# A change to a kernel

A Trainium2 kernel in raw Bass. Each change is traced through the code before it is run; then its result is given, and at the end why.

## The inputs

From the reference program:

~~~python
kernel_name = 'mk_flamingo_gated_d1_seqx_r8_ee8ec2'
~~~

The reference program's inputs, by name, type and shape:

~~~text
x: float32 [32, 128, 128]
ctx_1024: float32 [32, 128, 128]
g_xattn: float32 [1]
g_ffn: float32 [1]
L0_xattn_Wqkv: float32 [128, 384]
L0_xattn_bqkv: float32 [384]
L0_xattn_Wqkv_aux: float32 [128, 384]
L0_xattn_bqkv_aux: float32 [384]
L0_xattn_Wo: float32 [128, 128]
L0_xattn_bo: float32 [128]
L0_xattn_g: float32 [16]
L0_ffn_gate_w: float32 [64, 128]
L0_ffn_gate_bias: float32 [64]
L0_ffn_We_gate: float32 [64, 128, 64]
L0_ffn_We_up: float32 [64, 128, 64]
L0_ffn_We_down: float32 [64, 64, 128]
L0_ffn_Ws_gate: float32 [128, 64]
L0_ffn_Ws_up: float32 [128, 64]
L0_ffn_Ws_down: float32 [64, 128]
~~~

## The kernel

This version passes the check below. Parts that the changes do not touch are left out, as marked.

~~~python
from contextlib import ExitStack
import concourse.bass as bass
from concourse import mybir
F32 = mybir.dt.float32
F32R = mybir.dt.float32r
BF16 = mybir.dt.bfloat16
FP16 = mybir.dt.float16
ALU = mybir.AluOpType
ACT = mybir.ActivationFunctionType
AXX = mybir.AxisListType.X
P = 128
H, DH = 16, 8
PART = 3
Q_AT = (1, 2, 0)
K_AT = (0, 1, 2)
ROWS_S = 6 * DH
SHIFT = 60
PARTS_AT = (0, 68)
SCORE_ROWS = ((0, ROWS_S), (64, 68 + ROWS_S))
SHIFTED_ROWS = ((0, 64), (64, 68 + ROWS_S))
# ... lines 21 to 29 left out
NG, TG, TK = 8, 4, 8
ROUTE_SCALE = 2.5
LOW, MARK, LOWER, HIGH = -3.0e38, -3.2e38, -3.4e38, 3.0e38
class Map:
    def __init__(self, nc, base, end):
        self.nc, self.at, self.end = nc, base, end
    def __call__(self, name, shape, dt):
        size = {F32: 4, F32R: 4, BF16: 2, FP16: 2}[dt]
        for n in shape[1:]:
            size *= n
        t = self.nc.alloc_sbuf_tensor_at(name, shape, dt, offset=self.at)
        self.at += (size + 31) // 32 * 32
        assert self.at <= self.end, (name, self.at, self.end)
        return t
def wait(eng, sem, value):
    if isinstance(value, int) and value <= 0:
        return
    eng.wait_ge(sem, value)
def wait_tick(nc, sem, value, tick):
    wait(nc.vector, sem, value)
    if not isinstance(value, int):
        nc.vector.tensor_copy(tick[0:1, 1:2], tick[0:1, 0:1])
def build(nc, x, ctx, g_xattn, g_ffn, Wqkv, bqkv, Wqkv_aux, bqkv_aux, Wo, bo, g_head,
          gate_w, gate_bias, We_gate, We_up, We_down, Ws_gate, Ws_up, Ws_down, out):
    NB = x.shape[0]
    CH = 2
    TC = CH * P
    base = (nc.sbuf_base + 63) // 64 * 64
    end = nc.sbuf_usable_end
# ... lines 59 to 64 stand in the diff
        names = {}
        def sem(name):
            names[name] = ctx_.enter_context(nc.semaphore(name))
            return names[name]
        keep = Map(nc, base, end)
        ident = keep("ident", [P, P], F32)
        tick = keep("tick", [P, 2], F32)
        ident_bf = keep("ident_bf", [P, P], BF16)
        tg_x = keep("tg_x", [P, 1], F32)
        tg_f = keep("tg_f", [P, 1], F32)
        gw_in = keep("gw_in", [E, P], F32)
        gbias = keep("gbias", [P, E], F32)
        xld = keep("xld", [P, 4, P], F32)
        g_in, xl_in = sem("gate_loaded"), sem("x2_loaded_for_norm")
        NEX = E + 2
        NP = NEX // 2
        W_BYTES = 3 * NP * P * 4
        lo_base = (end - W_BYTES) // 32 * 32
        hi_base = lo_base - W_BYTES
        w_raw = Map(nc, lo_base, end)("weights_raw", [P, 3, NP, P], F32)
        w_lo = Map(nc, lo_base, end)("weights_lo", [P, 3, NP, P], F32R)
        w_hi = Map(nc, hi_base, lo_base)("weights_hi", [P, NP, 3, P], F32R)
        w_in = [sem(f"{n}_weights_loaded") for n in ("expert", "shared", "last_expert")]
        cw_in = [sem(f"cwb_loaded{i}") for i in range(2)]
        GP = 3
        w_zero = sem("w_zero")
        x2_st = [sem(f"x2_stored{i}") for i in range(2)]
        xhi0 = keep("xhi0", [P, 4 * P], F32R)
        xlo0 = keep("xlo0", [P, 4 * P], F32R)
        gwT = keep("gwT", [P, E], F32)
        wts_d = nc.dram_tensor("wts_scratch", (NB // 4, NEX, 4 * P), F32, kind="Internal").ap()
        cw_base = keep.at
        cw_end = cw_base + 2 * GP * 4 * P * 4
        m_cwb = Map(nc, cw_base, cw_end)
        cwb = [m_cwb(f"cwb{i}", [P, GP, 4 * P], F32) for i in range(2)]
        v = dict(locals())
        with ExitStack() as stage:
            attention(nc, stage, sem, Map(nc, cw_end, hi_base), Map(nc, cw_base, cw_end), psum, v)
        with ExitStack() as stage:
# ... lines 104 to 109 stand in the diff
    NEX, NP, gwT, wts_d, cw_in, cwb, GP = (v[n] for n in ("NEX", "NP", "gwT", "wts_d", "cw_in", "cwb", "GP"))
    xhi, xlo = v["xhi0"], v["xlo0"]
    NB, CH, TC = v["NB"], v["CH"], v["TC"]
    gw_in, gbias, xld, g_in, xl_in = v["gw_in"], v["gbias"], v["xld"], v["g_in"], v["xl_in"]
    NC = NB // CH
    BODY = 2 * CH
    LOOPS = NB // BODY
    NST = 3
    NX = 6
    HALF = P // 2
    HH = H // 2
    x2 = [m(f"x2_{i}", [P, CH, P], F32) for i in range(2)]
    late = NC - 3
    stack_q, stack_k = [], []
    for i in range(NST):
        if i == late % NST:
            late_base = m.at
        stack_q.append(m(f"stack_q{i}", [P, HH, CH, P], BF16))
        stack_k.append(m(f"stack_k{i}", [P, HH, CH, 2, P], BF16))
        if i == late % NST:
            m_late = Map(nc, late_base, m.at)
    kones = m("kones", [P, 4], BF16)
    xin = [m(f"xin{i}", [P, CH, P], F32) for i in range(NX)]
    cin = [m(f"cin{i}", [P, CH, P], F32) for i in range(2)]
    stats = m("stats", [P, CH, 6], F32)
    mv = m("mv", [P, CH, 2], F32)
    var = m("var", [P, CH], F32)
    rstd = m("rstd", [P, CH], F32)
    mhalf = m("mhalf", [P, CH], F32)
    xn = m("xn", [P, CH, P], F32)
    xcT = [m(f"xcT{i}", [P, 2, TC], F32) for i in range(2)]
    full_q = m_cw("full_q", [P, CH, P], F32)
    full_k = m_cw("full_k", [P, CH, 2, P], F32)
    parts_q = [m_cw(f"parts_q{i}", [P, PART, CH * P], BF16) for i in range(2)]
    parts_k = [m_cw(f"parts_k{i}", [P, PART, 2 * CH * P], BF16) for i in range(2)]
    rest = m("rest", [P, TC], F32)
    V = [m(f"V{i}", [P, 2, CH, H, VW], F32) for i in range(2)]
    prob = [m(f"prob{i}", [P, HPU * P], F32) for i in range(RP)]
    mx = [m(f"mx{i}", [P, 4, HH], F32) for i in range(2)]
    nmax = m("nmax", [P, 8, 2, HH], BF16)
    nmaxT = m("nmaxT", [4 * H, P], BF16)
    osb = m("osb", [P, 4, P], F32)
    rden = m("rden", [P, H, 2], F32)
    att = m("att", [P, 2, 2, H // 2, DH], F32)
# ... lines 154 to 166 left out
    scale = float(DH) ** -0.5
# ... lines 168 to 174 left out
    f_var, f_negm, f_rstd, f_shift, f_mhalf, f_wsum = (m(f"f_{n}", [P, K], F32) for n in (
        "var", "negm", "rstd", "shift", "mhalf", "wsum"))
# ... lines 177 to 185 left out
    f_best = m("f_best", [P, K, TK], F32)
    f_rep = m_late("f_rep", [P, K, E], F32)
    f_wsel, f_wnorm = f_masked, f_rep
    f_wT = m_late("f_wT", [NEX, T], F32)
    warm = m("warm", [P, 1], F32)
    s_bank, st_bank, o_bank, misc = psum[0:2], psum[2:4], psum[4:6], psum[6:8]
    GR = K * NG
    f_sig_p = s_bank[0][:, 0:K * E]
    f_sc_p = s_bank[0][:, K * E:K * E + 4 * GR].rearrange("p (g e) -> p g e", e=4)
    def spare(first, n):
        return s_bank[1][:, first * GR:(first + n) * GR].rearrange("p (g e) -> p g e", e=n)
    f_top_p, f_low_p, f_mid_b = spare(0, 2), spare(2, 2), spare(4, 2)
    f_tb_p, f_lb_p, f_top_c, f_mid_c, f_pen_p = (spare(6 + n, 1) for n in range(5))
    f_wsum_p = s_bank[1][:, 11 * GR:11 * GR + K]
    c_in, w_qkv_in, gate_in, wo_in = (sem(n) for n in ("biases_loaded", "wqkv_loaded", "gates_loaded", "wo_loaded"))
    ident_ok, ident_step = sem("ident_ready"), sem("ident_step")
    kones_ok, kones_rows = sem("ones_ready"), sem("kones_rows_ready")
    v_zero = sem("v_cleared")
    tanh_ok = sem("tanh_ready")
    cstep_a, cstep_v = sem("const_step_act"), sem("const_step_dve")
    wo_ok, bo_mm, bo_ok = sem("wo_gated"), sem("bo_projected"), sem("bo_row_ready")
    wqk_ok = sem("wqk_reordered")
    stack_zero = sem("stacks_ready")
    x_in = [sem(f"x_in{i}") for i in range(NX)]
    stats_ok, mv_ok, var_ok, rstd_ok, xn_ok = (sem(n) for n in ("ln_stats", "ln_mv", "ln_var", "ln_rstd", "xn_ready"))
    t_mm, t_ev = sem("transposes_done"), sem("xcT_ready")
    qk_mm, ka_mm, v_mm = sem("qk_projected"), sem("ka_projected"), sem("v_projected")
    qk_ev, ka_ev, v_ev = sem("qk_copied"), sem("ka_copied"), sem("v_ready")
# ... lines 214 to 219 stand in the diff
        "max_negated", "nmax_hi", "nmax_ready", "nmax_transposed", "nmaxT_ready"))
    neg = misc[1][:, P:P + 4 * HH].rearrange("p (e h) -> p e h", h=HH)
    shift, shift_zero = sem("shift_rows_loaded"), sem("shift_rows_cleared")
    stack_clear = sem("stacks_cleared")
    st_mm, p_ok, pv_ok = sem("shifted_scores"), sem("p_ready"), sem("pv_done")
    o_ev, ot_mm, rd_ok, at_ok = sem("o_copied"), sem("o_transposed"), sem("rden_ready"), sem("att_ready")
    at_mm, at_ev, wo_mm = sem("att_transposed"), sem("attT_ready"), sem("wo_done")
    xb_ok, x2_ok = sem("xres_biased"), sem("x2_ready")
    x2_st = v["x2_st"]
    cv_hi, cv_lo = sem("weights_hi_ready"), sem("weights_lo_ready")
    fc_ok, fg_mm, fg_ev = sem("first_consts"), sem("gate_w_transposed"), sem("gate_wT_ready")
    fst_ok, fmv_ok, fvar_ok, frs_ok, fxn_ok = (sem(f"first_{n}") for n in ("stats", "mv", "var", "rstd", "xn"))
    fxt_mm, fhi_ok, fxT_ok, flo_ok = (sem(f"first_{n}") for n in ("x2_transposed", "xhi", "xT", "xlo"))
    flg_mm, fe_ok, fs_ok, frt, frd_ok, frw_ok, fwt_mm = (sem(f"first_{n}") for n in (
        "logits", "exponentials", "sigmoids", "route_step", "route_denominators", "route_weights", "weights_turned"))
    warm_ok = sem("silu_table_warm")
    fwt_ev, fwt_st = sem("first_wT_ready"), sem("first_wT_stored")
    x_v = x.rearrange("(n k) t d -> n t k d", k=CH)
# ... lines 238 to 243 stand in the diff
    FIRST_E = E // LOOPS
    LAST_E = E - FIRST_E - EACH_E * (LOOPS - 3)
    wts_v = wts_d.rearrange("c (p two) t -> c two p t", two=2)
    x2_four = x2d.rearrange("(c k) t d -> c t k d", k=K)
    SPLIT_FROM, EACH_C = LOOPS - 4, 5
    SPLIT_AT = ([(r, k, u) for r in range(SPLIT_FROM, LOOPS - 1) for k in range(BODY) for u in ((1, 4), (0, 5, 6))[k % CH]]
                + [(LOOPS - 1, 1, u) for u in (1, 4, 5)])
    assert len(SPLIT_AT) == NP
    def pair_raw(q):
        return w_raw[:, :, q, :]
    def pair_lo(q):
        return w_lo[:, :, q, :]
    def pair_hi(q):
        return w_hi[:, q, :, :]
# ... lines 258 to 263 stand in the diff
    def bias_loads(sp):
        turned = lambda a: a.rearrange("(h d a) -> d h a", d=DH, a=1)
        for i, b in enumerate((turned(v["bqkv"][0:P]), turned(v["bqkv"][P:2 * P]), turned(v["bqkv_aux"][P:2 * P]))):
            sp.dma_start(bcol[:, i:i + 1], b, allow_slow_non_contiguous=True).then_inc(c_in, 16)
    def gate_half(eng, half):
        heads = v["g_head"][half * H // 2:(half + 1) * H // 2]
        for a in range(2):
            rows = slice(a * HALF, (a + 1) * HALF)
            eng.dma_start(gc[rows, half:half + 1].rearrange("p a -> p a"),
                          heads.rearrange("(h a b) -> h a b", a=1, b=1).to_broadcast([H // 2, DH, 1])
                          ).then_inc(gate_in, 16)
            bias = (v["bqkv"], v["bqkv_aux"])[a][2 * P + half * HALF:2 * P + (half + 1) * HALF]
            eng.dma_start(bv[rows, half:half + 1], col(bias), allow_slow_non_contiguous=True).then_inc(gate_in, 16)
            eng.dma_start(wo[rows, half, :], v["Wo"][half * HALF:(half + 1) * HALF, :]).then_inc(wo_in, 16)
    @block.sync
    def _(sp):
        def load_x(n):
            wait(sp, x2_ok, CH * (n - NX + 1))
            sp.dma_start(xin[n % NX][:], x_v[n]).then_inc(x_in[n % NX], 16)
            wait(sp, t_ev, n - 1)
            sp.dma_start(cin[n % 2][:], c_v[n]).then_inc(x_in[n % NX], 16)
        def store_q(n, i):
            wait(sp, lo_ok, SPLITS * n + 1)
            dst = q_d[n].rearrange("s p c t -> p s (c t)")
            sp.dma_start(dst[:, 0:PART], parts_q[i][:]).then_inc(q_st[i], 16)
            sp.dma_start(dst[:, PART], parts_q[i][:, Q_AT[0]]).then_inc(q_st[i], 16)
        def store_k(n, i):
            wait(sp, lo_ok, SPLITS * (n + 1))
            dst = k_d[n].rearrange("s p c a t -> p s (c a t)")
            sp.dma_start(dst[:, 2:2 + PART], parts_k[i][:]).then_inc(k_st[i], 16)
            sp.dma_start(dst[:, 0:2], parts_k[i][:, 0:2]).then_inc(k_st[i], 16)
        def pairs(rows, step, half, width):
            own = rows[:, half * width:(half + 1) * width]
            return bass.AP(own.tensor, own.offset, [[2 * width, PART * DH], [step * 2 * width, 2], [1, width]])
# ... lines 298 to 314 stand in the diff
                q0 = e0 // 2
            else:
                e0, ne, done = EACH_E * g + (FIRST_E - EACH_E), EACH_E, w_in[0]
                q0 = EACH_E // 2 * g + (FIRST_E - EACH_E) // 2
            nq = ne // 2
            up = (v["We_gate"], v["We_up"])[j]
            sp.dma_start(w_raw[:, j].rearrange("p q (two f) -> p (q two) f", two=2)[:, e0:e0 + ne, :],
                         up[e0:e0 + ne].rearrange("e d f -> d e f")).then_inc(done, 16)
            down = v["We_down"].rearrange("(p two) f d -> two f p d", two=2)[j]
            sp.dma_start(w_raw[j * F:(j + 1) * F, 2, q0:q0 + nq, :], down[:, q0:q0 + nq, :]).then_inc(done, 16)
        def small_weights(j):
            if j == 0:
                sp.dma_start(gw_in[:], v["gate_w"]).then_inc(g_in, 16)
                sp.dma_start(gbias[:], one(v["gate_bias"]).to_broadcast([P, E])).then_inc(g_in, 16)
            else:
                sp.dma_start(w_raw[:, 0, NP - 1, 0:F], v["Ws_gate"]).then_inc(w_in[1], 16)
                sp.dma_start(w_raw[:, 1, NP - 1, 0:F], v["Ws_up"]).then_inc(w_in[1], 16)
                sp.dma_start(w_raw[0:F, 2, NP - 1, :], v["Ws_down"]).then_inc(w_in[1], 16)
        def store_x2(n, i):
            wait(sp, x2_ok, CH * (n + 1))
            sp.dma_start(x2_v[n], x2[i][:]).then_inc(x2_st[i], 16)
        load_x(0)
        weight_loads(sp)
        load_x(1)
        bias_loads(sp)
        gate_half(sp, 1)
# ... lines 341 to 352 stand in the diff
        sp.wait_ge(stack_zero, 2)
        sp.wait_ge(stack_clear, NST)
        load_stack_q(1)
        load_stack_k(1)
        store_q(2, 0)
        def body(g, last):
            for j in range(2):
                n, i = 2 * g + j, j
                if n == 0:
                    sp.wait_ge(w_zero, 3)
                if n + 4 < NC:
                    load_x(n + 4)
                if not last:
                    load_stack_q(n + 2)
                    store_k(n + 2, i)
                if g < LOOPS - 2:
                    expert_weights(g, j)
                elif not last and j == 0:
                    expert_weights(g, 0)
                    expert_weights(g, 1)
                if not last:
                    load_stack_k(n + 2)
                if n > 0:
                    store_x2(n - 1, 1 - j)
                if n + 3 < NC:
                    store_q(n + 3, 1 - i)
                if g == 0:
                    small_weights(j)
                if g == LOOPS - 2 and j == 0:
                    for t in range(2):
                        sp.wait_ge(x2_st[t], 16)
                    sp.dma_start(xld[:], x2_four[0]).then_inc(xl_in, 16)
        for g in range(LOOPS - 2):
            body(g, False)
        body(LOOPS - 2, False)
        body(LOOPS - 1, True)
        sp.wait_ge(fxn_ok, 2)
        sp.dma_start(xld[:], x2_four[1]).then_inc(xl_in, 16)
        sp.wait_ge(fwt_ev, 1)
        sp.dma_start(wts_d[0], f_wT[:]).then_inc(fwt_st, 16)
# ... lines 393 to 400 stand in the diff
                             wts_v[0][half][GP * gr:GP * (gr + 1)].unsqueeze(0).to_broadcast([F, GP, T])
                             ).then_inc(cw_in[gr], 16)
        store_x2(NC - 1, 1)
    @block.gpsimd
    def _(pool):
        pool.memset(ident[:], 0.0).then_inc(ident_step, 1)
        pool.wait_ge(ident_step, 1)
        pool.affine_select(out=ident[:], in_=ident[:], compare_op=ALU.not_equal, fill=1.0, base=0,
                           pattern=[[-1, P]], channel_multiplier=1).then_inc(ident_step, 1)
        pool.wait_ge(ident_step, 2)
        pool.tensor_copy(ident_bf[:], ident[:]).then_inc(ident_ok, 1)
        pool.memset(mhalf[:], -0.5).then_inc(kones_ok, 1)
        pool.memset(ones[:], 1.0).then_inc(kones_ok, 1)
        pool.memset(zero[:], 0.0).then_inc(kones_ok, 1)
        pool.wait_ge(kones_ok, 3)
        def root(n):
            wait(pool, var_ok, n + 1)
            pool.tensor_tensor(rstd[:], var[:], mhalf[:], ALU.pow).then_inc(rstd_ok, 1)
        def split(n, half, c):
            e, i = SPLITS * n + half * (c + 1), n % 2
            at = slice(0, TC) if half == 0 else slice(c * TC, (c + 1) * TC)
            src = (full_q[:].rearrange("p c t -> p (c t)"), full_k[:].rearrange("p c a t -> p (c a t)"))[half][:, at]
# ... lines 423 to 429 stand in the diff
            pool.tensor_tensor(rest[:], src, hi, ALU.subtract).then_inc(rest_ok, 1)
            wait(pool, rest_ok, e + 1)
            pool.tensor_tensor(mid, rest[:], unit, ALU.mult).then_inc(mid_ok, 1)
            wait(pool, mid_ok, e + 1)
            pool.tensor_tensor(low, rest[:], mid, ALU.subtract).then_inc(lo_ok, 1)
        def splits(n):
            split(n, 0, 0)
            split(n, 1, 0)
            if n + 1 < NC:
                root(n + 1)
            split(n, 1, 1)
        def clear_shift(b):
# ... lines 442 to 448 stand in the diff
            wait(pool, x_in[n % NX], 32 * (n // NX + 1))
            wait(pool, xn_ok, n + 1)
            pool.tensor_tensor(xin[n % NX][:], xin[n % NX][:], bo_row[:].unsqueeze(1).to_broadcast([P, CH, P]),
                               ALU.add).then_inc(xb_ok, 1)
        def clear_v(i):
            pool.memset(V[i][:], 0.0).then_inc(v_zero, 1)
            pool.wait_ge(v_zero, 3 * i + 1)
            pool.memset(V[i][:, 0, :, :, DH], 1.0).then_inc(v_zero, 1)
            pool.memset(V[i][:, 1, :, :, 2 * DH + 1], 1.0).then_inc(v_zero, 1)
        clear_v(0)
        root(0)
        pool.wait_ge(xn_ok, 1)
        root(1)
        pool.wait_ge(xn_ok, 2)
        root(2)
        pool.wait_ge(wo_ok, 4)
        pool.memset(w_raw[:, 0, NP - 1, F:P], 0.0).then_inc(w_zero, 1)
        pool.memset(w_raw[:, 1, NP - 1, F:P], 0.0).then_inc(w_zero, 1)
        pool.wait_ge(w_zero, 2)
        pool.memset(w_raw[F:P, 2, NP - 1, :], 0.0).then_inc(w_zero, 1)
        pool.wait_ge(w_zero, 3)
        clear_v(1)
        pool.memset(f_mhalf[:], -0.5).then_inc(fc_ok, 1)
        pool.wait_ge(fc_ok, 1)
        pool.memset(f_gtop[:], HIGH).then_inc(fc_ok, 1)
        pool.wait_ge(fc_ok, 2)
        splits(2)
        def first_root():
# ... lines 477 to 484 left out
        def weights_done(n):
            if n < CH * SPLIT_FROM:
                return 0
            return EACH_C * (n - CH * SPLIT_FROM) + 2 if n < NC - 2 else NP
        def body(g, left):
            for j in range(2):
                n, b = 2 * g + j, BODY * g + CH * j
                if 0 < n and b - 1 + CH * NST < NB:
                    pool.wait_ge(lo_ok, SPLITS * (n + 3))
# ... lines 494 to 497 left out
                if n == NC - 2:
# ... lines 499 to 506 left out
                if b + CH * NST < NB:
# ... lines 508 to 510 left out
                if n + 3 < NC:
# ... lines 512 to 517 left out
    def _(act):
# ... lines 519 to 528 left out
        def clear_stack_q(i):
            return act.activation(stack_q[i][:].rearrange("p h c t -> p (h c t)").bitcast(F32),
                                  zero[:, 0:1].to_broadcast([P, HH * TC // 2]), ACT.Copy)
        def clear_last_stack():
            act.wait_ge(kones_rows, 1)
            clear_stack_q(NST - 1)
            for a in range(2):
                one_col = kones[:, 2 * a:2 * a + 2].bitcast(F32).unsqueeze(1).unsqueeze(1).to_broadcast([P, HH, CH, P // 2])
                ins = act.activation(stack_k[NST - 1][:, :, :, a, :].bitcast(F32), one_col, ACT.Copy)
            ins.then_inc(stack_clear, 1)
        def gates():
            act.wait_ge(gate_in, 16 * 10)
            act.activation(ge[:], gc[:], ACT.Exp, scale=-1.0).then_inc(cstep_a, 1)
            act.activation(tg_x[:], tg_x[:], ACT.Tanh).then_inc(tanh_ok, 1)
            act.activation(tg_f[:], tg_f[:], ACT.Tanh).then_inc(tanh_ok, 1)
        def evac_t(n, i):
            wait(act, t_mm, n + 1)
            act.activation(xcT[i][:].rearrange("p a t -> p (a t)"), misc[1][:], ACT.Copy).then_inc(t_ev, 1)
        def copy_qk(n):
            wait(act, qk_mm, n + 1)
            wait(act, lo_ok, SPLITS * n)
            for o, t in ((0, full_q[:]), (1, full_k[:, :, 0, :])):
                ins = act.activation(t, misc[0][:, o * TC:(o + 1) * TC].rearrange("p (c t) -> p c t", c=CH),
                                     ACT.Identity, bias=bcol[:, o:o + 1])
            ins.then_inc(qk_ev, 1)
        def copy_first_ka(n):
            wait(act, ka_mm, n + 1)
            act.activation(full_k[:, :, 1, :], misc[0][:, 0:TC].rearrange("p (c t) -> p c t", c=CH),
                           ACT.Identity, bias=bcol[:, 2:3]).then_inc(ka_ev, 1)
        def copy_v(n, i):
            wait(act, v_mm, n + 1)
            for a in range(2):
                c0 = a * (DH + 1)
                ins = act.activation(V[i][:, a, :, :, c0:c0 + DH],
                                     misc[0][:, a * TC:(a + 1) * TC].rearrange("p (c h d) -> p c h d", h=H, d=DH),
                                     ACT.Copy)
# ... lines 565 to 571 stand in the diff
            act.activation(prob[(UNITS * b + u) % RP][:], st_bank[u % 2][:], ACT.Exp, scale=scale).then_inc(p_ok, 1)
        def copy_o(b, par):
            wait(act, pv_ok, UNITS * (b + 1))
            wait(act, ot_mm, b)
            act.activation(osb[:].rearrange("p u q -> p (u q)"), o_bank[par][:], ACT.Copy).then_inc(o_ev, 1)
        def copy_att(b, par):
            wait(act, at_mm, b + 1)
            wait(act, wo_mm, b)
            act.activation(attT[:].rearrange("p a q -> p (a q)"), o_bank[par][:, 0:2 * P], ACT.Copy).then_inc(at_ev, 1)
        def high_of(q):
            act.activation(pair_hi(q), pair_raw(q), ACT.Copy).then_inc(cv_hi, 1)
        def first_gate():
            act.wait_ge(fg_mm, 1)
            act.activation(gwT[:], misc[0][:, 0:E], ACT.Copy).then_inc(fg_ev, 1)
        def first_norm(half):
            act.wait_ge(frs_ok, 2)
            for k in range(2 * half, 2 * half + 2):
                ins = act.activation(f_xn[:, k, :], xld[:, k, :], ACT.Identity, bias=f_shift[:, k:k + 1],
                                     scale=f_rstd[:, k:k + 1])
            ins.then_inc(fxn_ok, 1)
        def first_operand():
            act.wait_ge(fxt_mm, 1)
            act.activation(xhi[:], misc[0][:], ACT.Copy).then_inc(fhi_ok, 1)
        def first_xT():
            act.activation(f_xT[:], misc[0][:], ACT.Copy).then_inc(fxT_ok, 1)
        def first_exp():
            act.wait_ge(flg_mm, 1)
            act.activation(f_sig[:].rearrange("p k e -> p (k e)"), misc[0][:, 0:K * E], ACT.Exp,
                           scale=-1.0).then_inc(fe_ok, 1)
# ... lines 601 to 620 left out
        def body(g, left):
            last, before_last = left == 0, left == 1
            for k in range(BODY):
                b, n, i, odd = BODY * g + k, 2 * g + k // CH, k // CH, k % CH
                first = b == 0
                more = not (last and i == 1)
                for u in range(UNITS):
# ... lines 628 to 653 left out
                    if u == LAG and not first:
                        copy_o(b - 1, 1 - odd)
                    if u == 7 and not first:
                        copy_att(b - 1, 1 - odd)
                    if n + 3 < NC:
                        if u == (7 if first else 6) and not odd:
                            evac_t(n + 3, 1 - i)
                        if u == 1 and odd:
                            copy_qk(n + 3)
                    if (odd, u) == ((1, 4) if last else (0, 5)) and more:
# ... lines 664 to 675 left out
    def _(dve):
        nc.vector.memset(nmax[:], 0.0)
        nc.vector.memset(tick[:], 0.0).then_inc(cstep_v, 1)
        def shift_rows_of_k():
            dve.wait_ge(ident_ok, 1)
            by_source = ident[:, SHIFT:SHIFT + 8].rearrange("p (f a s) -> p a f s", f=2, a=2)
# ... lines 682 to 685 left out
        def clear_stack(i):
            for a in range(2):
                one_col = kones[:, 2 * a:2 * a + 2].bitcast(F32).unsqueeze(1).to_broadcast([P, HH * CH, P // 2])
                ins = nc.vector.tensor_copy(stack_k[i][:].rearrange("p h c a t -> p (h c) a t")[:, :, a, :].bitcast(F32), one_col)
# ... lines 690 to 731 left out
        def maxima(b, par, u):
# ... lines 733 to 735 left out
            f, h = S_HEAD[u] // HH, S_HEAD[u] % HH
            nc.vector.tensor_reduce(mx[par][:, 2 * f:2 * f + 2, h:h + 2].rearrange("p a h -> p h a"),
                                    s_bank[u % 2][:].rearrange("p (h a k) -> p h a k", h=2, a=2),
# ... lines 739 to 748 left out
        def evac_nmax(b):
            wait(dve, nm_mm, b + 1)
            wait(dve, shift, 16 * b)
            nc.vector.tensor_copy(nmaxT[:], misc[1][0:4 * H, 0:P // 2].bitcast(BF16)).then_inc(nm_ev, 1)
        def copy_ka(n):
            wait(dve, ka_mm, n + 1)
            nc.vector.tensor_scalar(full_k[:, :, 1, :], misc[0][:, 0:TC].rearrange("p (c t) -> p c t", c=CH),
                                    bcol[:, 2:3], None, ALU.add).then_inc(ka_ev, 1)
        def normalise(b, par):
# ... lines 758 to 760 left out
            nc.vector.reciprocal(rden[:], o[:, :, DH:2 * DH + 2:DH + 1]).then_inc(rd_ok, 1)
            wait(dve, rd_ok, b + 1)
            hh = H // 2
            for half in range(2):
                heads = slice(half * hh, (half + 1) * hh)
                ins = nc.vector.tensor_tensor(
                    att[:, half].rearrange("q a h d -> q h a d"),
                    o[:, heads, 0:2 * (DH + 1)].rearrange("q h (a e) -> q h a e", a=2)[:, :, :, 0:DH],
                    rden[:, heads, :].unsqueeze(3).to_broadcast([P, hh, 2, DH]), ALU.mult)
            ins.then_inc(at_ok, 1)
        def residual(b, n, i, odd):
            wait(dve, wo_mm, b + 1)
            wait(dve, xb_ok, n + 1)
            if not odd:
                wait(dve, x2_st[i], 8 * (n - i))
            nc.vector.scalar_tensor_tensor(out=x2[i][:, odd, :], in0=o_bank[odd][:, 0:P], scalar=tg_x[:, 0:1],
                                           in1=xin[n % NX][:, odd, :], op0=ALU.mult, op1=ALU.add).then_inc(x2_ok, 1)
# ... lines 778 to 887 left out
        def split(n, i, half, c):
            e = SPLITS * n + half * (c + 1)
            at = slice(0, TC) if half == 0 else slice(c * TC, (c + 1) * TC)
            src = (full_q[:].rearrange("p c t -> p (c t)"), full_k[:].rearrange("p c a t -> p (c a t)"))[half][:, at]
            rem = rest[:]
            hi, mid, low = ((parts_q, parts_k)[half][i][:, (Q_AT, K_AT)[half][s], at] for s in range(PART))
            wait(dve, (qk_ev, ka_ev)[half], n + 1)
            nc.vector.tensor_copy(hi, src).then_inc(hi_ok, 1)
            wait(dve, hi_ok, e + 1)
            wait(dve, lo_ok, e)
            nc.vector.tensor_tensor(rem, src, hi, ALU.subtract).then_inc(rest_ok, 1)
# ... lines 899 to 901 left out
            nc.vector.tensor_tensor(low, rem, mid, ALU.subtract).then_inc(lo_ok, 1)
# ... lines 903 to 922 left out
        for u in range(AHEAD):
            maxima(1, 1, u)
            if u == 4:
                copy_ka(2)
        norm_stats(3)
        def body(g, left):
            last = left == 0
            for k in range(BODY):
                b, n, i, odd = BODY * g + k, 2 * g + k // CH, k // CH, k % CH
                first = b == 0
                one_more, two_more = not (last and k == BODY - 1), not (last and k >= BODY - 2)
                for u in range(UNITS):
                    if u + AHEAD < UNITS:
                        if one_more:
                            maxima(b + 1, 1 - odd, u + AHEAD)
                    elif two_more:
                        maxima(b + 2, odd, u + AHEAD - UNITS)
                    if u == 2 and one_more:
                        evac_nmax(b + 1)
                    if u == 4 and first:
                        bias_row()
                    if u == 1 and b >= 2:
                        residual(b - 2, n - 1, 1 - i, odd)
                    if u == 3 and not odd and n + 3 < NC:
                        norm(n + 3)
                    if u == UNITS - AHEAD - 1 and one_more:
                        minus_max(b + 1, 1 - odd, min(n + 3 + odd, NC))
                    if u == 4 and not first:
# ... lines 951 to 957 stand in the diff
                    if last and k == 0 and u == 5:
                        first_lo()
                    if last and k == 2 and u > 2:
                        first_route(u - 3)
                    if last and k == 3 and u < 5:
                        for part in range(5 + 2 * u, min(7 + 2 * u, 14)):
                            first_route(part)
        for g in range(LOOPS - 2):
            body(g, 2)
        body(LOOPS - 2, 1)
        body(LOOPS - 1, 0)
        residual(NB - 2, NC - 1, 1, 0)
        normalise(NB - 1, 1)
        residual(NB - 1, NC - 1, 1, 1)
    @block.tensor
    def _(pe):
        def transposes(n, i):
            wait(pe, xn_ok, n + 1)
            wait(pe, x_in[n % NX], 32 * (n // NX + 1))
            for c in range(CH):
                nc.tensor.transpose(misc[1][:, c * P:(c + 1) * P], xn[:, c, :], ident[:])
            for c in range(CH):
                ins = nc.tensor.transpose(misc[1][:, TC + c * P:TC + (c + 1) * P], cin[i][:, c, :], ident[:])
            ins.then_inc(t_mm, 1)
        def project_qk(n, i):
            wait(pe, t_ev, n + 1)
            for o in range(2):
                ins = nc.tensor.matmul(misc[0][:, o * TC:(o + 1) * TC], wqk[:, o, :], xcT[i][:, 0, :],
                                       start=True, stop=True)
            ins.then_inc(qk_mm, 1)
        def project_ka(n, i):
            wait(pe, qk_ev, n + 1)
            nc.tensor.matmul(misc[0][:, 0:TC], wqk[:, 2, :], xcT[i][:, 1, :],
                             start=True, stop=True).then_inc(ka_mm, 1)
        def project_v(n, i, a):
            for c in range(CH):
                o = (a * CH + c) * P
                ins = nc.tensor.matmul(misc[0][:, o:o + P], xcT[i][:, a, c * P:(c + 1) * P],
                                       (wqkv, wqkva)[a][:, 2, :], start=True, stop=True)
            if a == 1:
                ins.then_inc(v_mm, 1)
# ... lines 999 to 1025 stand in the diff
            a, h0 = u % 2, (u // 2) * HPU
            if u == 0:
                wait(pe, v_ev, n + 1)
                wait(pe, x2_ok, b - 1)
            wait(pe, p_ok, UNITS * b + u + 1)
            for j in range(HPU):
                ins = nc.tensor.matmul(o_bank[par][VW * j:VW * (j + 1), (u // 2) * P:(u // 2 + 1) * P],
                                       V[i][:, a, par, h0 + j, :], prob[(UNITS * b + u) % RP][:, j * P:(j + 1) * P],
                                       start=a == 0, stop=a == 1)
            ins.then_inc(pv_ok, 1)
        def turn_o(b, par):
            wait(pe, o_ev, b + 1)
            for r in range(4):
                ins = nc.tensor.transpose(o_bank[par][:, r * P:(r + 1) * P], osb[:, r, :], ident[:])
            ins.then_inc(ot_mm, 1)
        def turn_att(b, par):
            wait(pe, at_ok, b + 1)
            for half in range(2):
                ins = nc.tensor.transpose(o_bank[par][:, half * P:(half + 1) * P],
                                          att[:, half].rearrange("q a h d -> q (a h d)"), ident[:])
            ins.then_inc(at_mm, 1)
        def out_proj(b, par):
            wait(pe, at_ev, b + 1)
            o = o_bank[par][:, 0:P]
            nc.tensor.matmul(o, attT[:, 0, :], wo[:, 0, :], start=True, stop=False)
            nc.tensor.matmul(o, attT[:, 1, :], wo[:, 1, :], start=False, stop=True).then_inc(wo_mm, 1)
        def turn_max(b):
            wait(pe, nm_ok, b + 1)
            nc.tensor.transpose(misc[1][:, 0:P // 2].bitcast(BF16),
                                nmax[:].rearrange("p e s h -> p (e s h)"), ident_bf[:]).then_inc(nm_mm, 1)
        def first_turn_gate():
            pe.wait_ge(g_in, 32)
            pe.wait_ge(v_ev, NC - 1)
# ... lines 1059 to 1072 left out
        def first_turn_w():
            pe.wait_ge(v_ev, NC)
# ... lines 1075 to 1109 left out
        def body(g, left):
            last, before_last = left == 0, left == 1
            for k in range(BODY):
                b, n, i, odd = BODY * g + k, 2 * g + k // CH, k // CH, k % CH
# ... lines 1114 to 1116 left out
                for u in range(UNITS):
# ... lines 1118 to 1129 left out
                    if u == 4 and not first:
                        turn_o(b - 1, 1 - odd)
                    if u >= LAG:
                        weighted(b, odd, u - LAG, n, i)
                    elif not first:
                        weighted(b - 1, 1 - odd, u + UNITS - LAG, n if odd else n - 1, i if odd else 1 - i)
                    if u == 0 and not second:
                        out_proj(b - 2, odd)
# ... lines 1138 to 1140 left out
                    if u == 6 and not first:
                        turn_att(b - 1, 1 - odd)
# ... lines 1143 to 1145 left out
                    if last and more and odd and u in (2, 3):
# ... lines 1147 to 1149 left out
                    if not last and not odd and u in (3, 4):
                        if u == 3:
                            wait(pe, ka_ev, min(n + 3, NC))
                        project_v(n + 1, (i + 1) % 2, u - 3)
                    if n + 3 < NC:
                        if not odd and u == (6 if first else 5):
# ... lines 1156 to 1159 left out
                        if odd and u == 0:
                            wait(pe, v_ev, n + 2)
                            project_qk(n + 3, 1 - i)
                        if odd and u == 3:
# ... lines 1164 to 1176 left out
        for u in range(LAG):
            weighted(NB - 1, 1, u + UNITS - LAG, NC - 1, 1)
# ... lines 1179 to 1182 left out
def experts(nc, ctx_, sem, m, psum, v):
# ... lines 1184 to 1187 left out
    NEX, NP, NB = v["NEX"], v["NP"], v["NB"]
# ... lines 1189 to 1556 left out
    def _(pe):
# ... lines 1558 to 1597 left out
        def body(g, last):
            for j in range(2):
# ... lines 1600 to 1602 left out
                for q in range(NP):
# ... lines 1604 to 1611 left out
                    elif not first:
# ... lines 1613 to 1636 left out
def kernel(**inputs):
# ... lines 1638 to 1643 left out
    for name in _INS:
        a = _np.ascontiguousarray(inputs[name])
        arrays[f"in_{name}_dram"] = a
        args.append(nc.dram_tensor(f"in_{name}_dram", a.shape, _mybir.dt.from_np(a.dtype), kind="ExternalInput").ap())
    for i, (shape, dtype) in enumerate(_OUTS):
        dt = _mybir.dt.from_np(_np.dtype(dtype))
        args.append(nc.dram_tensor(f"out_{i}_dram", shape, dt, kind="ExternalOutput").ap())
# ... lines 1651 to 1654 left out
~~~

## The check

Each version is built for the chip and then run in the instruction-level simulator with its race detector on. The run must end, and the outputs must be finite and agree with the reference within bounds. A version can fail by a data race, a semaphore race, a deadlock, NaN or inf, wrong values, a read of memory that it has not written, or a refusal by the build. The simulator fills memory that was never written with NaN and refuses most reads of bytes that still belong to an earlier tile.

## Change 1, to the kernel above

~~~diff
--- before.py
+++ after.py
@@ -59,6 +59,8 @@
     BODIES = NB // (2 * CH)
     x2d = nc.dram_tensor("x2_scratch", (NB, P, P), F32, kind="Internal").ap()
     q_d = nc.dram_tensor("q_scratch", (NB // CH, PART + 1, P, CH, P), BF16, kind="Internal").ap()
+    q0_d = nc.dram_tensor("first_q_scratch", (CH, PART + 1, P, P), BF16, kind="Internal").ap()
+    k0_d = nc.dram_tensor("first_k_scratch", (CH, PART + 2, P, 2, P), BF16, kind="Internal").ap()
     k_d = nc.dram_tensor("k_scratch", (NB // CH, PART + 2, P, CH, 2, P), BF16, kind="Internal").ap()
     with ExitStack() as ctx_:
         psum = [ctx_.enter_context(nc.psum_tensor(f"bank{i}", [P, 512], F32)) for i in range(8)]
@@ -104,6 +106,7 @@
             experts(nc, stage, sem, Map(nc, cw_end, hi_base), psum, v)
 def attention(nc, ctx_, sem, m, m_cw, psum, v):
     x, ctx, x2d, q_d, k_d = v["x"], v["ctx"], v["x2d"], v["q_d"], v["k_d"]
+    q0_d, k0_d = v["q0_d"], v["k0_d"]
     tick = v["tick"]
     ident, ident_bf, tg_x, tg_f = v["ident"], v["ident_bf"], v["tg_x"], v["tg_f"]
     w_raw, w_lo, w_hi, w_in, w_zero = v["w_raw"], v["w_lo"], v["w_hi"], v["w_in"], v["w_zero"]
@@ -214,6 +217,8 @@
     hi_ok, rest_ok, mid_ok, lo_ok = sem("parts_hi"), sem("parts_rest"), sem("parts_mid"), sem("parts_low")
     q_st = [sem(f"q_parts_stored{i}") for i in range(2)]
     k_st = [sem(f"k_parts_stored{i}") for i in range(2)]
+    q_first, k_first = sem("first_q_parts_stored"), [sem(f"first_k_parts_stored{c}") for c in range(CH)]
+    stk0 = [[sem(f"first_stack_half{a}_loaded{c}") for c in range(CH)] for a in range(2)]
     stk = [[sem(f"stack_half{a}_loaded{i}") for i in range(NST)] for a in range(2)]
     s_mm, mx_ok = sem("scores_for_max"), sem("max_taken")
     nm_neg, nm_hi, nm_ok, nm_mm, nm_ev = (sem(n) for n in (
@@ -238,6 +243,8 @@
     c_v = ctx.rearrange("(n k) t d -> n t k d", k=CH)
     x2_v = x2d.rearrange("(n k) t d -> n t k d", k=CH)
     q_v = q_d.rearrange("n s (d h) c t -> n (s d) (h c t)", d=DH)
+    q0_v = q0_d.rearrange("c s (d h) t -> c (s d) (h t)", d=DH)
+    k0_v = k0_d.rearrange("c s (d h) a t -> c (s d) (h a t)", d=DH)
     k_v = k_d.rearrange("n s (d h) c a t -> n (s d) (h c a t)", d=DH)
     SPLITS = 1 + CH
     EACH_E = 10
@@ -258,6 +265,12 @@
     block = ctx_.enter_context(nc.Block())
     one = lambda a: a.rearrange("(a n) -> a n", a=1)
     col = lambda a: a.rearrange("(n a) -> n a", a=1)
+    def q_of(n):
+        own = stack_q[n % NST][:]
+        return own if n else own.rearrange("p h c t -> p (h c t)").rearrange("p (c h t) -> p h c t", c=CH, h=HH)
+    def k_of(n):
+        own = stack_k[n % NST][:]
+        return own if n else own.rearrange("p h c a t -> p (h c a t)").rearrange("p (c h a t) -> p h c a t", c=CH, h=HH, a=2)
     def weight_loads(sp):
         sp.dma_start(wqkv[:], v["Wqkv"].rearrange("d (o n) -> d o n", o=3)).then_inc(w_qkv_in, 16)
         sp.dma_start(wqkva[:], v["Wqkv_aux"].rearrange("d (o n) -> d o n", o=3)).then_inc(w_qkv_in, 16)
@@ -298,17 +311,39 @@
         def load_stack_q(n):
             s = n % NST
             wait(sp, st_mm, UNITS * CH * (n - NST + 1))
-            wait(sp, q_st[n % 2], 32 * (n // 2 + 1))
+            wait(sp, q_st[n % 2], 32 * ((n + 1) // 2))
             for half in (1, 0):
                 sp.dma_start(stack_q[s][PARTS_AT[half]:PARTS_AT[half] + ROWS_S].rearrange("p h c t -> p (h c t)"),
                              pairs(q_v[n], DH, half, HH * TC)).then_inc(stk[half][s], 16)
         def load_stack_k(n):
             s = n % NST
             wait(sp, st_mm, UNITS * CH * (n - NST + 1))
-            wait(sp, k_st[n % 2], 32 * (n // 2 + 1))
+            wait(sp, k_st[n % 2], 32 * ((n + 1) // 2))
             for half in (1, 0):
                 sp.dma_start(stack_k[s][PARTS_AT[half]:PARTS_AT[half] + ROWS_S].rearrange("p h c a t -> p (h c a t)"),
                              pairs(k_v[n], 2 * DH, half, 2 * HH * TC)).then_inc(stk[half][s], 16)
+        def store_first_q():
+            wait(sp, lo_ok, 1)
+            for c in range(CH):
+                src = parts_q[0][:, :, c * P:(c + 1) * P]
+                dst = q0_d[c].rearrange("s p t -> p s t")
+                sp.dma_start(dst[:, 0:PART], src).then_inc(q_first, 16)
+                sp.dma_start(dst[:, PART], src[:, Q_AT[0]]).then_inc(q_first, 16)
+        def store_first_k(c):
+            wait(sp, lo_ok, 2 + c)
+            src = parts_k[0][:, :, 2 * c * P:2 * (c + 1) * P]
+            dst = k0_d[c].rearrange("s p a t -> p s (a t)")
+            sp.dma_start(dst[:, 2:2 + PART], src).then_inc(k_first[c], 16)
+            sp.dma_start(dst[:, 0:2], src[:, 0:2]).then_inc(k_first[c], 16)
+        def load_first(c):
+            wait(sp, q_first, 64)
+            for half in (1, 0):
+                sp.dma_start(q_of(0)[PARTS_AT[half]:PARTS_AT[half] + ROWS_S, :, c].rearrange("p h t -> p (h t)"),
+                             pairs(q0_v[c], DH, half, HH * P)).then_inc(stk0[half][c], 16)
+            wait(sp, k_first[c], 32)
+            for half in (1, 0):
+                sp.dma_start(k_of(0)[PARTS_AT[half]:PARTS_AT[half] + ROWS_S, :, c].rearrange("p h a t -> p (h a t)"),
+                             pairs(k0_v[c], 2 * DH, half, 2 * HH * P)).then_inc(stk0[half][c], 16)
         def expert_weights(g, j):
             if g in (0, LOOPS - 2):
                 e0, ne, done = ((0, FIRST_E, w_in[0]), (E - LAST_E, LAST_E, w_in[2]))[g > 0]
@@ -341,12 +376,13 @@
         sp.dma_start(tg_f[:], one(v["g_ffn"]).to_broadcast([P, 1])).then_inc(gate_in, 16)
         sp.dma_start(bo_row[:], one(v["bo"]).to_broadcast([P, P])).then_inc(wo_in, 16)
         load_x(2)
-        store_q(0, 0)
-        store_k(0, 0)
+        store_first_q()
+        store_first_k(0)
         sp.wait_ge(stack_zero, 1)
         sp.wait_ge(stack_clear, 1)
-        load_stack_q(0)
-        load_stack_k(0)
+        load_first(0)
+        store_first_k(1)
+        load_first(1)
         load_x(3)
         store_q(1, 1)
         store_k(1, 1)
@@ -393,8 +429,8 @@
         sp.wait_ge(fwt_st, 16)
         sp.wait_ge(lo_ok, SPLITS * NC)
         for i in range(2):
-            sp.wait_ge(q_st[i], 32 * (NC // 2))
-            sp.wait_ge(k_st[i], 32 * (NC // 2))
+            sp.wait_ge(q_st[i], 32 * (NC // 2 - 1 + i))
+            sp.wait_ge(k_st[i], 32 * (NC // 2 - 1 + i))
         for gr in range(2):
             for half in range(2):
                 sp.dma_start(cwb[gr][half * F:(half + 1) * F, :, :],
@@ -423,7 +459,12 @@
             hi, mid, low = ((parts_q, parts_k)[half][i][:, (Q_AT, K_AT)[half][s], at] for s in range(PART))
             unit = ones[:, 0:1].to_broadcast([P, TC])
             wait(pool, (qk_ev, ka_ev)[half], n + 1)
-            wait(pool, (q_st, k_st)[half][i], 32 * (n // 2))
+            if n == 2 and half == 0:
+                wait(pool, q_first, 64)
+            elif n == 2:
+                wait(pool, k_first[c], 32)
+            else:
+                wait(pool, (q_st, k_st)[half][i], 32 * ((n - 1) // 2))
             pool.tensor_tensor(hi, src, unit, ALU.mult).then_inc(hi_ok, 1)
             wait(pool, hi_ok, e + 1)
             wait(pool, lo_ok, e)
@@ -442,7 +483,7 @@
             n, c = b // CH, b % CH
             wait(pool, st_mm, UNITS * (b + 1))
             none = zero[64:68, 0:1].unsqueeze(1).to_broadcast([4, HH, P // 2])
-            pool.tensor_tensor(stack_q[n % NST][64:68, :, c, :].bitcast(F32), none, none,
+            pool.tensor_tensor(q_of(n)[64:68, :, c, :].bitcast(F32), none, none,
                                ALU.add).then_inc(shift_zero, 1)
             wait(pool, shift_zero, b + 1)
         def bias_res(n):
@@ -565,7 +606,7 @@
             ins.then_inc(v_ev, 1)
         def shift_rows(b):
             wait(act, nm_ev, b + 1)
-            act.dma_start(stack_q[b // CH % NST][SHIFT:SHIFT + 8, :, b % CH, :], nmaxT[:]).then_inc(shift, 16)
+            act.dma_start(q_of(b // CH)[SHIFT:SHIFT + 8, :, b % CH, :], nmaxT[:]).then_inc(shift, 16)
         def exps(b, u):
             wait(act, st_mm, UNITS * b + u + 1)
             wait(act, pv_ok, UNITS * b + u + 1 - RP)
@@ -951,7 +992,7 @@
                         normalise(b - 1, 1 - odd)
                     if u == 4 and odd and n + 3 < NC:
                         copy_ka(n + 3)
-                    if u == 5 and odd and n + 4 < NC:
+                    if u == 6 and not odd and n + 4 < NC:
                         norm_stats(n + 4)
                     if left == 1 and k == 2 and u in (1, 3, 5):
                         first_stats(u // 2)
@@ -999,27 +1040,30 @@
         def scores(b, u, j):
             n, c, s = b // CH, b % CH, b // CH % NST
             h = S_HEAD[u] + j
-            if c == 0 and j == 0 and u in (0, 3):
-                wait(pe, stk[h // HH][s], 32 * (n // NST + 1))
+            if (c == 0 or n == 0) and j == 0 and u in (0, 3):
+                if n == 0:
+                    wait(pe, stk0[h // HH][c], 32)
+                else:
+                    wait(pe, stk[h // HH][s], 32 * ((n - 1) // NST + 1 if s else n // NST))
             if u == 0 and j == 0:
-                wait(pe, shift_zero, b - CH * NST + 1)
+                wait(pe, shift_zero, CH if n == NST else b - CH * NST + 1)
             if j == 0:
                 wait(pe, mx_ok, UNITS * b + u - 1)
             at = slice(*SCORE_ROWS[h // HH])
-            ins = nc.tensor.matmul(s_bank[u % 2][:, j * TC:(j + 1) * TC], stack_q[s][at, h % HH, c, :],
-                                   stack_k[s][at, h % HH, c].rearrange("p a t -> p (a t)"), start=True, stop=True)
+            ins = nc.tensor.matmul(s_bank[u % 2][:, j * TC:(j + 1) * TC], q_of(n)[at, h % HH, c, :],
+                                   k_of(n)[at, h % HH, c].rearrange("p a t -> p (a t)"), start=True, stop=True)
             if j == 1:
                 ins.then_inc(s_mm, 1)
         def shifted(b, u, j):
-            c, s = b % CH, b // CH % NST
+            n, c = b // CH, b % CH
             a, h = u % 2, (u // 2) * HPU + j
             if u == 0 and j == 0:
                 wait(pe, shift, 16 * (b + 1))
             if j == 0:
                 wait(pe, p_ok, UNITS * b + u - 1)
             at = slice(*SHIFTED_ROWS[h // HH])
-            ins = nc.tensor.matmul(st_bank[u % 2][:, j * P:(j + 1) * P], stack_k[s][at, h % HH, c, a, :],
-                                   stack_q[s][at, h % HH, c, :], start=True, stop=True)
+            ins = nc.tensor.matmul(st_bank[u % 2][:, j * P:(j + 1) * P], k_of(n)[at, h % HH, c, a, :],
+                                   q_of(n)[at, h % HH, c, :], start=True, stop=True)
             if j == HPU - 1:
                 ins.then_inc(st_mm, 1)
         def weighted(b, par, u, n, i):
~~~

### Trace

1. Hunks in order.
   - New DRAM scratch `q0_d` (CH, 4, P, P) and `k0_d` (CH, 5, P, 2, P), passed through `v`.
   - Seven new semaphores: `q_first`, `k_first[c]`, `stk0[half][c]`. New views `q0_v`, `k0_v`.
   - `q_of`/`k_of`: block 0 sees its slot-0 stack as (c h t) / (c h a t) instead of (h c t) / (h c a t).
   - `load_stack_q`/`load_stack_k` thresholds change; `store_first_q`, `store_first_k`, `load_first` are added; startup order on sync changes; the final `q_st`/`k_st` waits change.
   - The Pool split waits change; `clear_shift`, `shift_rows`, `scores` and `shifted` go through the views; the `stk` and `shift_zero` waits change.
   - DVE `norm_stats(n + 4)` moves from odd u=5 to even u=6.

2. Shapes of the first stores. `parts_q[0][:, :, c*P:(c+1)*P]` is [128,3,128], and `dst[:, 0:PART]` is [128,3,128]. For k, columns 256c to 256c+255 give [128,3,256] against (a t)=256. Column order in `parts_k` is c, a, t because src is `full_k ... "p c a t -> p (c a t)"`, so the slice is exactly chunk c. The fourth q part repeats `Q_AT[0]`, and k parts 0 and 1 are doubled, as in `store_q`/`store_k`. The scratch content matches the old content per chunk.

3. Shapes of the first loads. In `q0_v[c]` a row (s d) spans h t = 16·128 = 2048 elements. `pairs` with width HH·P = 1024 steps 2·width = 2048 per row and DH rows for the second copy: rows 0..23 and 8..31 of 32. In `k0_v[c]` the row is 4096, width 2048, the second copy 16 rows on: up to row 39 of 40. Both stay in bounds. The destination `q_of(0)[rows, :, c]` has h stride 128 and t stride 1, so it merges to 1024; k merges h, a, t to 2048. Shapes agree with 48 rows.

4. Does a load of chunk 1 hit bytes that PE reads for chunk 0? Chunk 0 of q is elements 0..1023 per partition and chunk 1 is 1024..2047; in k the split is at 2048. They are disjoint, and `shift_rows(0)` writes rows 60..67 while loads touch 0..47 and 68..115. Initial contents: zeros for q, and `one_col` for k depends only on a (innermost after h and c), so the fill is the same under either layout.

5. Store waits. DVE `split` gives e = 0 for q, 1 for k chunk 0, 2 for k chunk 1, so `wait(sp, lo_ok, 1)` and `wait(sp, lo_ok, 2 + c)` match. `q_first` gets 2·2·16 = 64, waited at 64. `k_first[c]` gets 32, waited at 32. The Trainium skill on DMA warns that only the full count proves all transfers landed; both waits are for the full total, so no partial sum can satisfy them.

6. `q_st`/`k_st` recount without block 0. Slot 0 holds n=2,4,...; `32 * ((n + 1) // 2)` gives 32 for 2 and 64 for 4. Slot 1: n=1 gives 32, n=3 gives 64. Final: slot 0 has NC/2−1 stores, slot 1 NC/2, which equals `NC // 2 - 1 + i`. Pool reuse: n=3 waits `(3-1)//2` = 1 store in slot 1 (n=1); n=4 waits 1 in slot 0 (n=2); n=5 waits 2. Block 2 overwrites what block 0 stored, and waits for `q_first` 64 and `k_first[c]` 32 with the same c columns.

7. `stk` recount. Each load adds 16+16 per half. Slot 0 now first counts at n=3: `n // NST` gives 1, then 2 at n=6. Slot 1: n=1 gives (0//3)+1 = 1, n=4 gives 2. Slot 2: n=2 gives 1, n=5 gives 2. For n=0 the wait is `stk0[half][c]` at 32, now made for c=0 and c=1. `S_HEAD` is left out, but the units 0 and 3 serve each b alike.

8. Slot 0 goes back to the (h c t) layout at n=3. Does b=6 read rows 64..67 left non-zero by b=1? Cell (h, c=0) at 256h covers old chunk 0 for h<4 and old chunk 1 for h≥4, so both clears are needed. `CH if n == NST` waits for 2, at b=6 and b=7 alike; b=8 returns to 3. Loads for n=3 wait `st_mm` ≥ UNITS·CH, after both old blocks' shifted matmuls. Rows 60..63 are outside SCORE_ROWS (0,48), and `shift_rows(6)` rewrites them for the heads read. This closes.

9. Could the stronger wait deadlock? `clear_shift(1)` falls in the Pool body at n=1 behind `lo_ok` ≥ SPLITS·4 and `st_mm` for b=1; neither depends on the scores of b=6, which PE issues several blocks later.

10. Startup cycles. Sync now does q stores, k chunk 0, the stack clears, `load_first(0)`, k chunk 1, `load_first(1)`. `lo_ok` 3 comes from the first splits, whose printed waits are `qk_ev`, `ka_ev` and their own chain; none is on a sync load of the stack. Pool `splits(2)` waits for semaphores raised earlier on sync than `store_q(2, 0)`, which needs `lo_ok` 7. No cycle.

11. `norm_stats(n + 4)` at b=2n, u=6. At n=0 the order on DVE is `norm_stats(3)` in the prologue, `norm(3)` at u=3, then `norm_stats(4)` at u=6. `norm(4)` comes at b=2, u=3. So `var`, `mv` and `stats` are replaced only after the norm that uses them, and `norm` needs `rstd_ok` from the root that read `var`; its body is left out, but the order norm then stats is the same as before.

12. Could the earlier place block on `load_x(n + 4)`? That load needs `x2_ok` ≥ 2(n−1), reached by `residual(2n-3)` at b=2n−1, u=1. Ahead of it on sync stand `store_k(n+1)` and `store_q(n+2)`, the latter needing `lo_ok` 3(n+2)+1. Pool gets there from `copy_qk(n+2)` at odd u=1 of block n−1; `root(n+2)`, which lies before it, needs `norm_stats(n+2)`, issued still earlier. The `cin` part needs `t_ev` n+3, raised in block n−1 (in the prologue for n=0). Everything precedes b=2n, u=6 on DVE. At n=0 `w_zero` ≥ 3 precedes `splits(2)` on Pool with no link to DVE's loop. For n ≥ NC−4 the call is absent, so `first_stats` is not disturbed.

13. Late reuse of `parts_*` by `cwb`: block 0's stores were waited for by sync itself in `load_first`. DRAM reads of `q_d[0]`/`k_d[0]` no longer occur, since `load_stack` begins at 1. Seven more semaphores sit against the 256 on the core, of which some are reserved; the total cannot be formed from the printed lines, and the printed ones are below it.

14. Operands. `clear_shift` keeps shape [4,8,64] in F32; matmul operands keep unit inner step and start rows 0 or 64; the `shift_rows` output keeps [8,8,128].

15. Weighing: no fault was found. The riskiest new access is the b=6 score read of slot 0 after the layout change, closed by `CH if n == NST`. A lesser doubt is the moved `norm_stats`, whose body is unseen. The forecast is a pass.

Verdict before the run: it passes the check (chance of passing: 85 in 100).

### Result

The version passed the check.

## Why change 1 passed

A near version failed with a data race:

~~~text
RaceCondition: Single-core race (core 0)
READ(stack_q0_67) without proper synchronization with prior op WRITE(stack_q0_67) which is Pool instruction #54, but this READ is only synchronized with Pool instructions through #53.
Prior Instruction I-650 :  PL TensorTensor wait:S[shifted_scores]>=16 out=[dt.float32@stack_q0_67_set+66048:[[1024, 4], [1, 512]]] in=[dt.float32@zero_115_set+64:[[1, 4], [0, 8], [0, 64]], dt.float32@zero_115_set+64:[[1, 4], [0, 8], [0, 64]]] op=AluOpType.add  update:S[shift_rows_cleared]++1
[cut]
~~~

From that version to this one:

~~~diff
--- before.py
+++ after.py
@@ -1047,5 +1047,5 @@
                     wait(pe, stk[h // HH][s], 32 * ((n - 1) // NST + 1 if s else n // NST))
             if u == 0 and j == 0:
-                wait(pe, shift_zero, b - CH * NST + 1)
+                wait(pe, shift_zero, CH if n == NST else b - CH * NST + 1)
             if j == 0:
                 wait(pe, mx_ok, UNITS * b + u - 1)
~~~

The place that could most easily have broken is the first reuse of slot 0. `q_of(0)` stores block 0's queries as (c h t), while n=3 reads the same bytes as (h c t). At b=6 (c=0), the cell of head h starts at element 256·(h % HH). Cells 0–3 therefore lie in elements 0–1023, which `clear_shift(0)` zeroed in rows 64–67, and cells 4–7 in 1024–2047, which `clear_shift(1)` zeroed there. Scores of the upper half of the heads read rows 64–67 (`SCORE_ROWS[1]`), so both clears must come first. The rule comes from the code's address arithmetic: a wait that counts clears must cover every old block whose bytes the new layout reads. `CH if n == NST` waits for 2.

The near version waits for `b - CH * NST + 1` = 1 at b=6. Its message names the Pool write that waits for `shifted_scores>=16`. Its output offset 66048 is 64·1024 + 512 F32 words, that is row 64 at bf16 element 1024: the chunk-1 clear. The read was ordered only through Pool #53, one instruction short of #54. The reading instruction is cut from the message; it is likely a score matmul of b=6 for an upper-half head with h % HH of 4 or more. At b=7 both formulas give 2, and from b=8 the layout no longer changes, so the old count is enough.

On a chip. No chip run of this version is shown, and a pass in the simulator leaves that open.

The trace in hindsight. The forecast was right. Step 8 decided it: it found that cell 256h crosses into old chunk 1 for h≥4 and that both clears are needed, which is the order the near version lacked. Step 9's placement of `clear_shift(1)`, step 10's claim about the first splits and step 11's `norm_stats` order rest partly on left-out lines. The passing run settles, for the simulator, the doubt about the moved `norm_stats`, the semaphore total and the startup order.

To carry over. When one block of a reused buffer gets a different layout, map the first later block's reads in the new layout back to the old one, and check that its wait counts every earlier clear whose bytes it touches.
